# A change to a kernel

A Trainium2 kernel in raw Bass. Each change is traced through the code before it is run; then its result is given, and at the end why.

## The inputs

From the reference program:

~~~python
kernel_name = 'mk_adj_ffn_d2_adj_256_98c791'
~~~

The reference program's inputs, by name, type and shape:

~~~text
x: float32 [64, 256, 256]
adj: float32 [64, 256, 256]
nodemask: float32 [64, 256]
L0_gnn_W: float32 [256, 256]
L0_gnn_b: float32 [256]
L0_ffn_sW1: float32 [256, 256]
L0_ffn_sb1: float32 [256]
L0_ffn_sW2: float32 [256, 128]
L0_ffn_sb2: float32 [128]
L0_ffn_sW3: float32 [128, 256]
L0_ffn_sb3: float32 [256]
L0_ffn_eW1: float32 [4, 256, 128]
L0_ffn_eb1: float32 [4, 128]
L0_ffn_eW2: float32 [4, 128, 64]
L0_ffn_eb2: float32 [4, 64]
L0_ffn_eW3: float32 [4, 64, 256]
L0_ffn_eb3: float32 [4, 256]
L0_ffn_gW: float32 [256, 4]
L0_ffn_gb: float32 [4]
L1_gnn_W: float32 [256, 256]
L1_gnn_b: float32 [256]
L1_ffn_router_w: float32 [8, 256]
L1_ffn_w1: float32 [8, 256, 256]
L1_ffn_b1: float32 [8, 256]
L1_ffn_w2: float32 [8, 256, 256]
L1_ffn_b2: float32 [8, 256]
~~~

## The kernel

This version passes the check below. Parts that the changes do not touch are left out, as marked.

~~~python
from contextlib import ExitStack
import numpy as np
import concourse.bass as bass
from concourse import mybir
fp32 = mybir.dt.float32
f32r = mybir.dt.float32r
bf16 = mybir.dt.bfloat16
i32 = mybir.dt.int32
ALU = mybir.AluOpType
ACT = mybir.ActivationFunctionType
AX = mybir.AxisListType
P = 128
GRAPHS, N, D = 64, 256, 256
TOK = GRAPHS * N
T = 4
PT = T * P
PAIRS = GRAPHS // 2
RING = 4
KD = D // P
E0, E1 = 4, 8
# ... lines 21 to 23 left out
ROW = D + 4
CAP = TOK + P
NJ = TOK // P + E1
TILES = 2 * NJ
R = 2 * E1
# ... lines 29 to 31 left out
C_REV8, C_REV4, C_CAP, C_TOK, C_J, C_PAD = 514, 522, 526, 526 + R, 530 + R, 530 + R + NJ
C_POW = C_PAD + ROW
C_ALL = C_POW + PACK
def constants():
# ... lines 36 to 48 left out
    c[:, C_CAP:C_CAP + R] = np.tile(CAP * np.arange(E1), 2)
    c[:, C_TOK:C_TOK + T] = P * np.arange(T)[None, :] + p[:, None]
    c[:, C_J:C_J + NJ] = P * np.arange(NJ)
# ... lines 52 to 61 left out
SPLIT = {j for j, _ in JOBS if j[:2] in ("xT", "AT", "T0", "T1", "S1", "S2", "E1") and not j.startswith("xT3")}
# ... lines 63 to 78 left out
LOW_ROW = 32
def build(nc, a, out):
    routed = [nc.dram_tensor(f"routed{r}", (E1 * CAP + E1 * P, ROW), fp32, kind="Internal").ap() for r in range(2)]
    bias_parts = nc.dram_tensor("bias_parts", (2, 2 * E1, D), fp32, kind="Internal").ap()
    ctx = ExitStack()
    with ctx:
        def sem(name):
            return ctx.enter_context(nc.semaphore(name))
        def keep(name, shape, dt=fp32, stack=ctx):
            return stack.enter_context(nc.sbuf_tensor(name, shape, dt))
        cst = keep("cst", [P, C_ALL])
        ones_r = keep("ones_r", [P, PT], f32r)
        id_r = keep("id_r", [P, P], f32r)
        sel_r = keep("sel_r", [P, 2 * P], f32r)
        tri_b = keep("tri_b", [P, P], bf16)
        ones_b = keep("ones_b", [P, P], bf16)
        w0h = keep("w0h", [P, W0_COLS], f32r)
        w0l = keep("w0l", [P, W0_COLS], f32r)
        brow = keep("brow", [P, B0_COLS], f32r)
        o_bias = keep("o_bias", [P, D], f32r)
        eb2 = keep("eb2", [P, 2])
        rW = keep("rW", [P, KD, E1])
        gb = keep("gb", [P, E0])
        gWp = keep("gWp", [P, KD, 2 * E0], f32r)
# ... lines 103 to 113 stand in the diff
        btmp = keep("btmp", [P, B0_COLS], f32r, stage_stack)
        ostage = keep("ostage", [16, D], fp32, stage_stack)
        ohi = keep("ohi", [16, D], f32r, stage_stack)
        olo = keep("olo", [16, D], f32r, stage_stack)
        otmp = keep("otmp", [16, D], fp32, stage_stack)
        mb_stage = keep("mb_stage", [2 * E1, D], fp32, stage_stack)
        mb_hi = keep("mb_hi", [2 * E1, D], f32r, stage_stack)
        mb_lo = keep("mb_lo", [2 * E1, D], f32r, stage_stack)
        stage_stack.close()
        A = ExitStack()
        def ka(name, shape, dt=fp32):
            return keep(name, shape, dt, A)
        xnY = ka("xnY", [P, T, D])
        xThY, xTlY = ka("xThY", [P, KD, PT], f32r), ka("xTlY", [P, KD, PT], f32r)
# ... lines 128 to 134 stand in the diff
        ATl = [ka(f"ATl_{s}", [P, 2, 2, N], f32r) for s in range(RING)]
        junk = ka("junk", [P, T, N], bf16)
# ... lines 137 to 144 stand in the diff
        ef = ka("ef", [P, 2, PT])
        cbT = ka("cbT", [P, PT], f32r)
        cb = ka("cb", [P, T, 16], f32r)
        st = {q: ka("st" + q, [P, T, 6]) for q in "0123"}
        mv = {q: ka("mv" + q, [P, T, 2]) for q in "0123"}
        vp = {q: ka("vp" + q, [P, 16]) for q in "0123"}
        rs = {q: ka("rs" + q, [P, 16]) for q in "0123"}
        deg, dz, nz = ka("deg", [P, T]), ka("dz", [P, T]), ka("nz", [P, T])
        dsc = [ka(f"dsc_{s}", [P, 3, T]) for s in range(RING)]
        ch = {n: ka("ch_" + n, [P, 2 * T, E1]) for n in ("lg", "key", "ex", "pr", "r1", "oh1", "r2", "oh2", "msk", "w", "c")}
        cs = {n: ka("cs_" + n, [P, 2 * T]) for n in ("m", "s", "rs", "a", "b", "m2", "s2", "rs2")}
# ... lines 156 to 162 stand in the diff
        tab_f = keep("tab_f", [P, 2 * TILES], fp32, C)
        packs_i = keep("packs_i", [P, TILES // PACK], i32, C)
        packs_f = keep("packs_f", [P, TILES // PACK], fp32, C)
        def kc(name, shape, dt=fp32):
            return keep(name, shape, dt, C)
        WC = 2 * KD * D
        b1r = kc("b1r", [P, 2 * E1 * D], f32r)
        U, UT, V2 = 8, 2, 2
        UNITS = TILES // UT
        LONG = 2 * U
# ... lines 173 to 187 stand in the diff
        hf = [kc(f"hf_{v}", [P, UT * D]) for v in range(V2)]
# ... lines 189 to 195 stand in the diff
        hi_done = [sem(f"hi_done{b}") for b in range(8)]
        bank_free = [sem(f"bank_free{b}") for b in range(8)]
        w_loaded, w_hi, w_ready = sem("w_loaded"), sem("w_hi"), sem("w_ready")
        mb_kept = sem("mb_kept")
        bias_loaded, o_copied = sem("bias_loaded"), sem("o_copied")
        misc = sem("setup_steps")
        x_loaded, adj_loaded = [sem(f"x_loaded{s}") for s in range(RING)], [sem(f"adj_loaded{s}") for s in range(2)]
        deg_ready = sem("deg_ready")
        var_ready = {q: sem("var_ready" + q) for q in "0123"}
        rstd_ready = {q: sem("rstd_ready" + q) for q in "0123"}
        xn_ready = {q: sem("xn_ready" + q) for q in "0123"}
        nb_steps = sem("power_steps")
        scale_ready = sem("scale_ready")
        x1_ready, x3_ready, x3_summed = sem("x1_ready"), sem("x3_ready"), sem("x3_summed")
        shift_ready, exp_ready, diff_ready, exp2_ready, cb_ready = (sem(s) for s in ("shift_ready", "exp_ready", "diff_ready", "exp2_ready", "cb_ready"))
        gh_ready, gl_ready = sem("gh_ready"), sem("gl_ready")
        mask_ready, idx_ready = sem("mask_ready"), sem("idx_ready")
        choice_steps, dz_ready = sem("choice_steps"), sem("dz_ready")
# ... lines 214 to 219 stand in the diff
        mw_loaded = [sem(f"mw_loaded{h}") for h in range(4)]
        slot_used = sem("slot_used")
        g_loaded = [sem(f"g_loaded{u}") for u in range(U)]
        returned = [sem(f"returned{u}") for u in range(U)]
        rows_full, gT_hi, gT_lo = sem("rows_full"), sem("gT_hi"), sem("gT_lo")
# ... lines 225 to 231 stand in the diff
            turn, a_turn, first = n
            return first * per + k if a_turn == 0 else turn * (a_turn * per) + (first * per + k)
        def ago(n, d):
            return n[0], n[1], n[2] - d
        def slot(n, ring=RING):
            return n[2] % ring
        def rows_of(n, per, count):
            return bass.ds(val(n, per, 0), count)
        def w0(half, name, lo, cols):
            c0, _ = W0[name]
            return (w0h, w0l)[half][:, c0 + lo:c0 + lo + cols]
# ... lines 243 to 246 left out
        def loaded(engine, table, first, count, most):
            return nc.values_load_multi_w_load_instructions(table[0:1, bass.ds(first, count)], engines=(engine,), min_val=0, max_val=most)[1]
        STEPS = PAIRS + RING - 1
        FIRST = RING
        TURNS = (PAIRS - 1 - FIRST) // RING
        def over_steps(eng, step):
# ... lines 253 to 257 left out
            for k in range(FIRST + TURNS * RING, STEPS):
# ... lines 259 to 266 left out
        def active(n):
            return n[1] != 0 or 0 <= n[2] < PAIRS
        def starts(n):
            return n[2] + 1 < PAIRS if n[1] == 0 else True
        MIXED, LAST = HALF_UNIT // LONG, UNITS // LONG
        SPLIT_AT = HALF_UNIT - MIXED * LONG
        def over_units(eng, unit, second=lambda: None):
            with eng.Fori(0, MIXED) as j:
                for u in range(LONG):
                    unit(j, u, 0)
            for u in range(SPLIT_AT):
                unit(MIXED, u, 0)
            second()
            for u in range(SPLIT_AT, LONG):
                unit(MIXED, u, 1)
            with eng.Fori(MIXED + 1, LAST) as j:
                for u in range(LONG):
                    unit(j, u, 1)
            for u in range(UNITS - LAST * LONG):
                unit(LAST, u, 1)
# ... lines 287 to 295 left out
        def _(sp):
# ... lines 297 to 315 left out
            def load(n):
                rows = rows_of(n, PT, PT)
                sp.dma_start(x[slot(n)][:, :, :], a["x"][rows, :].rearrange("(t p) f -> p t f", p=P)).then_inc(x_loaded[slot(n)], 16)
            def load_adj(n):
                rows = rows_of(n, PT, PT)
                sp.dma_start(adj[slot(n, 2)][:, :, :], a["adj"][rows, :].rearrange("(t p) f -> p t f", p=P)).then_inc(adj_loaded[slot(n, 2)], 16)
            fillers = cst[:, C_PAD:C_PAD + ROW]
            sp.wait_ge(w_loaded, 16 * 16)
            sp.wait_ge(misc, 16)
            for r in range(2):
                for e in range(E1):
                    sp.dma_start(routed[r][E1 * CAP + e * P:E1 * CAP + (e + 1) * P, :], fillers).then_inc(padded, 16)
            sp.wait_ge(mb_steps, 1)
            for i, part in enumerate((mb_hi, mb_lo)):
                sp.dma_start(bias_parts[i], part[:, :].bitcast(fp32)).then_inc(mb_kept, 16)
            def load_experts():
                last, quarter = (None, 0, PAIRS - 1), E1 // 4
                sp.wait_ge(bank_free[BANK["M1g1"]], val(last, USES[BANK["M1g1"]], USE["M1g1"] + 1))
                for h in range(4):
                    experts = mstage[:, h * quarter * WC:(h + 1) * quarter * WC].rearrange("p (e w k n) -> p e w k n", e=quarter, w=2, k=KD)
                    for w, name in enumerate(("w1", "w2")):
                        for e in range(quarter):
                            sp.dma_start(experts[:, e, w, :, :], kp(a[name][h * quarter + e])).then_inc(mw_loaded[h], 16)
            def step(k):
                d, nxt = ago(k, 3), ago(k, -1)
                if k[1] == 0 and k[2] == STEPS - 1:
# ... lines 342 to 344 left out
                        sp.wait_ge(bank_full[BANK["ATg1"]], val(ago(k, 1), USES[BANK["ATg1"]], USE["ATg1"]))
                        hold(sp)
                        sp.wait_ge(deg_ready, val(ago(k, 1), 1, 1))
                        hold(sp)
                    load_adj(nxt)
                if active(d):
                    sp.wait_ge(x3_summed, val(d, 1, 1))
                    hold(sp)
                    sp.dma_start(out[rows_of(d, PT, PT), :].rearrange("(t p) f -> p t f", p=P), xo[:, :, :]).then_inc(x3_stored, 16)
                if starts(k):
# ... lines 355 to 379 stand in the diff
        def _(act):
            def freed(job, n, ins):
                ins.then_inc(bank_free[BANK[job]], 1)
            def full(job, n):
                act.wait_ge(bank_full[BANK[job]], val(n, USES[BANK[job]], USE[job]))
            def high(job, n, dst, func=ACT.Copy):
                full(job, n)
                nc.scalar.activation(dst, ps[BANK[job]][:, :], func).then_inc(hi_done[BANK[job]], 1)
            def high_scaled(job, n, dst, gph, d):
                full(job, n)
                for i in range(2):
                    t = 2 * gph + i
                    ins = nc.scalar.activation(dst[:, t, :], ps[BANK[job]][:, i * D:(i + 1) * D], ACT.Copy, scale=d[:, t:t + 1])
# ... lines 393 to 408 left out
            def degrees(n):
                act.wait_ge(adj_loaded[slot(n, 2)], adj_value(n))
                for t in range(T):
                    ins = nc.scalar.activation(junk[:, t, :], adj[slot(n, 2)][:, t, :], ACT.Copy, accum_out=deg[:, t:t + 1])
                ins.then_inc(deg_ready, 1)
            def lead_rows(n):
                for i in range(KD):
                    high(f"xT0k{i}", n, xThA[:, i, :])
            def lead_adj(n):
                for q in range(2):
                    high(f"ATg{q}", n, ATh[slot(n)][:, q, :, :].rearrange("p a b -> p (a b)"))
            def router_in(n, i):
# ... lines 421 to 429 stand in the diff
                    lead_rows(a)
                    lead_adj(a)
                if A:
                    act.wait_ge(scale_ready, val(a, 1, 1))
                    high_scaled("T0g0", a, ThA, 0, dsc[slot(a)][:, 0, :])
                if B:
                    for i in range(KD):
                        high(f"xT1k{i}", b, xThB[:, i, :])
                if D_:
                    router_in(d, 0)
                if A:
                    high_scaled("T0g1", a, ThA, 1, dsc[slot(a)][:, 0, :])
                if D_:
                    router_in(d, 1)
                if starts(k):
                    degrees(nxt)
                if C_:
                    norm(c, "2", x[slot(c)], xnY)
# ... lines 448 to 456 stand in the diff
                if C_:
                    for i in range(KD):
                        high(f"xT2k{i}", c, xThY[:, i, :])
                if B:
                    for i in range(2):
                        high(f"E1e{i}", b, hh[:, 2 + i, :], ACT.Relu)
                    high("S2", b, s2h[:, :], ACT.Relu)
# ... lines 464 to 469 stand in the diff
                if B:
                    high("E1e2", b, hh[:, 0, :], ACT.Relu)
                    expert_out(0, b)
                    high("E1e3", b, hh[:, 1, :], ACT.Relu)
                if starts(k):
                    norm(nxt, "0", x[slot(nxt)], xnA)
                if B:
                    full("CBT", b)
                    nc.scalar.activation(cbT[0:16, :], ps[BANK["CBT"]][0:16, :], ACT.Copy).then_inc(bank_free[BANK["CBT"]], 1)
                if C_:
                    for q in range(2):
                        conv_out(f"M1g{q}", c, xnY, q, dsc[slot(c)][:, 2, :])
                if B:
                    expert_out(1, b)
                    for i in range(2):
                        act.wait_ge(bank_free[BANK[f"G{i}"]], val(b, USES[BANK[f"G{i}"]], USE[f"G{i}"] + 1))
                        nc.scalar.activation(gh[:, i, :], ef[:, i, :], ACT.Copy).then_inc(gh_ready, 1)
                if starts(k):
                    lead_rows(nxt)
                if A:
                    norm(a, "1", x[slot(a)], xnB)
                if starts(k):
                    lead_adj(nxt)
                if C_:
                    act.wait_ge(scattered[slot(c, 2)], scatter_value(c))
                    norm(c, "3", x[slot(c)], pay[slot(c, 2)])
            rows = bass.ds(0, PT)
# ... lines 497 to 499 left out
            for row in (0, LOW_ROW):
                for name, src in (("g0", a["g0b"]), ("g1", a["g1b"]), ("sb1", a["sb1"]), ("eb1", a["eb1"]), ("sb2", a["sb2"])):
                    flat = src if len(src.shape) == 1 else src.rearrange("e n -> (e n)")
                    n = flat.shape[0]
                    act.dma_start(bstage[row:row + 1, B0[name]:B0[name] + n], flat.rearrange("(a n) -> a n", a=1)).then_inc(bias_loaded, 16)
            for r0 in (0, 4, 8):
                act.dma_start(ostage[r0:r0 + 4, :], a["eb3"]).then_inc(bias_loaded, 16)
            for r0 in (12, 13):
                act.dma_start(ostage[r0:r0 + 1, :], a["sb3"].rearrange("(a n) -> a n", a=1)).then_inc(bias_loaded, 16)
            for b in range(2):
                act.dma_start(eb2[:, b:b + 1], a["eb2"].rearrange("e (g a) -> (e g) a", a=1)[b * P:(b + 1) * P, :]).then_inc(bias_loaded, 16)
            act.dma_start(gb[:, :], a["gb"].rearrange("(a n) -> a n", a=1).to_broadcast([P, E0])).then_inc(bias_loaded, 16)
            for w, name in enumerate(("b1", "b2")):
                act.dma_start(mb_stage[w * E1:(w + 1) * E1, :], a[name]).then_inc(bias_loaded, 16)
            degrees((None, 0, 0))
            act.wait_ge(w_loaded, 16 * 16)
            for i in range(4):
                cols = slice(i * W0_COLS // 4, (i + 1) * W0_COLS // 4)
# ... lines 518 to 528 stand in the diff
                act.wait_ge(rows_full, n + 1)
                nc.scalar.activation(gTh[v][:, :], ps[v][:, :], ACT.Copy).then_inc(gT_hi, 1)
            def gelu(t, u, later):
                n, v = unit_of(t, u, later), (u + later) % V2
                act.wait_ge(hid_full, n + 1)
                nc.scalar.activation(hf[v][:, :], ps[2 + v][:, :], ACT.Gelu).then_inc(hf_ready, 1)
            def hidden_high(t, u):
                n, v = unit_of(t, u), u % V2
                act.wait_ge(hidT_full, n + 1)
                nc.scalar.activation(hTh[v][:, :], ps[4 + v][:, :], ACT.Copy).then_inc(hT_hi, 1)
            def weighted(t, u):
# ... lines 540 to 543 left out
                for i in range(UT):
                    ins = nc.scalar.activation(ysb[u % U][:, i, :], ps[6 + v][:, i * D:(i + 1) * D], ACT.Copy, scale=wsel[u % U][:, i, 0:1])
# ... lines 546 to 556 left out
            over_units(act, unit)
        @block.vector
        def _(dve):
            V = nc.vector
            def low(job, n, dst, hi, op=None):
                dve.wait_ge(hi_done[BANK[job]], val(n, HI_USES[BANK[job]], HI_USE[job]))
                bank = ps[BANK[job]]
                if op is None:
                    ins = V.tensor_tensor(dst, bank[:, :], hi, ALU.subtract)
                else:
                    ins = V.scalar_tensor_tensor(out=dst, in0=bank[:, :], scalar=0.0, in1=hi, op0=op, op1=ALU.subtract)
                ins.then_inc(bank_free[BANK[job]], 1)
            def low_scaled(job, n, dst, hi, gph, d):
                dve.wait_ge(hi_done[BANK[job]], val(n, HI_USES[BANK[job]], HI_USE[job]))
                for i in range(2):
                    t = 2 * gph + i
                    ins = V.scalar_tensor_tensor(out=dst[:, t, :], in0=ps[BANK[job]][:, i * D:(i + 1) * D], scalar=d[:, t:t + 1],
                                                 in1=hi[:, t, :].bitcast(fp32), op0=ALU.mult, op1=ALU.subtract)
# ... lines 575 to 601 left out
            def choices(b, d, B, D_):
# ... lines 603 to 610 left out
                F = slice(None)
                if B:
# ... lines 613 to 629 left out
                after(V.tensor_reduce(cs["m"][:, :], ch["lg"][:, :, :], axis=AX.X, op=ALU.max))
                settle()
                after(V.tensor_tensor(ch["r1"][:, :, :], ch["lg"][:, :, :], b8(cs["m"][:, :]), ALU.subtract))
# ... lines 633 to 638 left out
                after(V.tensor_reduce(cs["a"][:, :], ch["r1"][:, :, :], axis=AX.X, op=ALU.max))
# ... lines 640 to 645 left out
                after(V.tensor_reduce(cs["m2"][:, :], ch["r1"][:, :, :], axis=AX.X, op=ALU.max))
# ... lines 647 to 653 left out
                after(V.tensor_reduce(cs["b"][:, :], ch["r1"][:, :, :], axis=AX.X, op=ALU.max))
                dve.wait_ge(exp_ready, val(b, 1, 1))
                after(V.reduce_sum(cs["s"][:, :], ch["ex"][:, :, :], axis=AX.X))
# ... lines 657 to 662 left out
                if D_:
                    V.tensor_copy(mb[:, :, 0:E1], ch["oh1"][:, T:2 * T, :])
                    V.tensor_copy(mb[:, :, E1:R], ch["oh2"][:, T:2 * T, :]).then_inc(mask_ready, 1)
# ... lines 666 to 668 left out
                V.tensor_tensor(ch["w"][:, 0:T, :], ch["pr"][:, 0:T, :], cs["rs"][:, 0:T].unsqueeze(2).to_broadcast([P, T, E1]), ALU.subtract)\
# ... lines 670 to 674 left out
                after(V.reduce_sum(cs["s2"][:, :], ch["w"][:, :, :], axis=AX.X))
# ... lines 676 to 684 left out
                if B:
# ... lines 686 to 689 left out
                    V.tensor_tensor(cb[:, :, 8:12], ch["c"][:, 0:T, 0:E0], cb[:, :, 0:4].bitcast(fp32), ALU.subtract).then_inc(cb_ready, 1)
# ... lines 691 to 694 left out
                if D_:
# ... lines 696 to 699 left out
                    after(V.reduce_sum(pay[s][:, :, D:D + 1], rt["q1"][:, :, :], axis=AX.X))
                    after(V.reduce_sum(pay[s][:, :, D + 1:D + 2], rt["q2"][:, :, :], axis=AX.X))
                    after(V.tensor_copy(pay[s][:, :, D + 2:ROW], tok[:, :].unsqueeze(2).to_broadcast([P, T, 2])))
# ... lines 703 to 705 left out
                    after(V.tensor_tensor(rt["pos"][:, :, :], ps[BANK[job]][:, 0:T * R].rearrange("p (t e) -> p t e", t=T),
                                          base[:, :].unsqueeze(1).to_broadcast([P, T, R]), ALU.add))
                    settle()
                    after(V.tensor_tensor(rt["q1"][:, :, :], rt["pos"][:, :, 0:E1], ch["oh1"][:, T:2 * T, :], ALU.mult))
                    after(V.tensor_tensor(rt["q2"][:, :, :], rt["pos"][:, :, E1:R], ch["oh2"][:, T:2 * T, :], ALU.mult))
                    V.tensor_tensor(base[:, :], ps[BANK[job]][:, T * R:(T + 1) * R], base[:, :], ALU.add).then_inc(bank_free[BANK[job]], 1)
                    after(V.tensor_scalar(tok[:, :], tok[:, :], float(PT), None, ALU.add))
                    yield
                    settle()
                    after(V.reduce_sum(idx_f[:, 0, :], rt["q1"][:, :, :], axis=AX.X))
                    after(V.reduce_sum(idx_f[:, 1, :], rt["q2"][:, :, :], axis=AX.X))
                    settle()
                    V.tensor_copy(idx[s][:, :, :], idx_f[:, :, :]).then_inc(idx_ready, 1)
                else:
                    V.sem_inc(choice_steps, 11)
                    k[0] += 11
                assert k[0] == CHOICE_STEPS, k[0]
            def lead_rows(n):
                for i in range(KD):
                    low(f"xT0k{i}", n, xTlA[:, i, :], xThA[:, i, :].bitcast(fp32))
            def lead_adj(n):
# ... lines 727 to 735 stand in the diff
                    lead_rows(a)
                    lead_adj(a)
                if A:
                    low_scaled("T0g0", a, TlA, ThA, 0, dsc[slot(a)][:, 0, :])
                if B:
                    for i in range(KD):
                        low(f"xT1k{i}", b, xTlB[:, i, :], xThB[:, i, :].bitcast(fp32))
                if C_:
                    stats(c, "2", x[slot(c)])
                if A:
                    low_scaled("T0g1", a, TlA, ThA, 1, dsc[slot(a)][:, 0, :])
                if B:
# ... lines 748 to 756 left out
                for i in range(2):
                    if B:
# ... lines 759 to 764 left out
                if B:
# ... lines 766 to 771 left out
                for i in range(2):
                    if B:
# ... lines 774 to 783 left out
                if B:
                    for i in range(2):
                        job = f"G{i}"
# ... lines 787 to 789 left out
                    for i in range(2):
                        dve.wait_ge(gh_ready, val(b, 2, i + 1))
                        V.tensor_tensor(gl[:, i, :], ef[:, i, :], gh[:, i, :].bitcast(fp32), ALU.subtract).then_inc(gl_ready, 1)
# ... lines 793 to 799 left out
                if B:
# ... lines 801 to 811 left out
            V.memset(minus_half[:, :], -0.5)
# ... lines 813 to 818 left out
            V.memset(otmp[:, :], 1.0).then_inc(dve_setup, 1)
            dve.wait_ge(dve_setup, 1)
            V.memset(cb[:, :, 12:14].bitcast(fp32), 1.0)
            V.memset(ones_r[:, :].bitcast(fp32), 1.0).then_inc(dve_setup, 1)
            dve.wait_ge(dve_setup, 2)
# ... lines 824 to 827 left out
            V.tensor_copy(base[:, :], cst[:, C_CAP:C_CAP + R])
            V.tensor_copy(tok[:, :], cst[:, C_TOK:C_TOK + T])
            dve.wait_ge(mask_turned, 1)
            V.tensor_copy(mask_cols[:, :], ps[0][:, 0:P]).then_inc(dve_setup, 1)
            dve.wait_ge(dve_setup, 3)
# ... lines 833 to 840 left out
            V.tensor_copy(brow[:, :], bstage[:, :]).then_inc(dve_setup, 1)
            V.tensor_copy(ohi[:, :], ostage[:, :])
            V.tensor_copy(mb_hi[:, :], mb_stage[:, :]).then_inc(dve_setup, 1)
            dve.wait_ge(dve_setup, 5)
            V.tensor_tensor(mb_lo[:, :], mb_stage[:, :], mb_hi[:, :].bitcast(fp32), ALU.subtract).then_inc(mb_steps, 1)
            V.tensor_copy(btmp[LOW_ROW:LOW_ROW + 1, :], brow[LOW_ROW:LOW_ROW + 1, :].bitcast(fp32)).then_inc(dve_setup, 1)
            V.tensor_tensor(olo[:, :], ostage[:, :], ohi[:, :].bitcast(fp32), ALU.subtract).then_inc(dve_setup, 1)
            dve.wait_ge(dve_setup, 7)
            V.tensor_tensor(brow[LOW_ROW:LOW_ROW + 1, :], bstage[LOW_ROW:LOW_ROW + 1, :], btmp[LOW_ROW:LOW_ROW + 1, :].bitcast(fp32), ALU.subtract)
            V.tensor_scalar(otmp[:, :], ohi[:, :].bitcast(fp32), cst[0:16, C_MH:C_MH + 1], None, ALU.mult)
            V.memset(o_bias[:, :].bitcast(fp32), 0.0).then_inc(dve_setup, 1)
            dve.wait_ge(dve_setup, 8)
            V.scalar_tensor_tensor(out=o_bias[0:16, :], in0=olo[:, :].bitcast(fp32), scalar=cst[0:16, C_ML:C_ML + 1], in1=otmp[:, :],
                                   op0=ALU.mult, op1=ALU.add)
            for i in range(4):
                dve.wait_ge(w_hi, i + 1)
                cols = slice(i * W0_COLS // 4, (i + 1) * W0_COLS // 4)
                V.tensor_tensor(w0l[:, cols], stage[:, cols], w0h[:, cols].bitcast(fp32), ALU.subtract).then_inc(w_ready, 1)
# ... lines 859 to 863 left out
            dve.wait_ge(idx_ready, PAIRS)
            k = [0]
            def b_step(ins):
                k[0] += 1
                ins.then_inc(b_steps, 1)
                dve.wait_ge(b_steps, k[0])
            V.tensor_copy(cnt_i[:, 0:R], base[:, :]).then_inc(counts_ready, 1)
            dve.wait_ge(counts_ready, 1)
            b_step(V.tensor_tensor(cnt_f[:, 0:R], base[:, :], cst[:, C_CAP:C_CAP + R], ALU.subtract))
            b_step(V.tensor_scalar(cnt_f[:, 0:R], cnt_f[:, 0:R], float(P - 1), None, ALU.add))
            b_step(V.tensor_copy(cnt_i[:, R:2 * R], cnt_f[:, 0:R]))
            b_step(V.tensor_scalar(cnt_i[:, 2 * R:3 * R], cnt_i[:, R:2 * R], 7, None, ALU.logical_shift_right))
            b_step(V.tensor_copy(cnt_f[:, R:2 * R], cnt_i[:, 2 * R:3 * R]))
            b_step(V.tensor_scalar(cnt_f[:, R:2 * R], cnt_f[:, R:2 * R], float(P), None, ALU.mult))
            b_step(V.tensor_copy(cnt_f[:, 2 * R:3 * R], cnt_f[:, R:2 * R]))
            rows_to = cnt_f[:, 2 * R:3 * R].rearrange("p (r e) -> p r e", r=2)
            for e in range(1, E1):
                b_step(V.tensor_tensor(rows_to[:, :, e:e + 1], rows_to[:, :, e:e + 1], rows_to[:, :, e - 1:e], ALU.add))
# ... lines 882 to 888 stand in the diff
                firsts, experts = (tab_f[:, h * TILES + r * NJ:h * TILES + (r + 1) * NJ] for h in range(2))
                b_step(V.reduce_sum(firsts, jumps[:, :, :], axis=AX.X))
                b_step(V.reduce_sum(experts, ends_before[:, :, 0:E1 - 1], axis=AX.X))
                b_step(V.tensor_tensor(firsts, firsts, cst[:, C_J:C_J + NJ], ALU.add))
                eight = lambda ap: ap.rearrange("p (j i) -> p j i", i=PACK)
                mine = slice(r * NJ // PACK, (r + 1) * NJ // PACK)
                b_step(V.tensor_tensor(eight(experts), eight(experts), cst[:, C_POW:C_POW + PACK].unsqueeze(1).to_broadcast([P, NJ // PACK, PACK]), ALU.mult))
                b_step(V.reduce_sum(packs_f[:, mine], eight(experts), axis=AX.X))
# ... lines 897 to 907 stand in the diff
                dve.wait_ge(gT_hi, n + 1)
                V.tensor_tensor(gTl[v][:, :], ps[v][:, :], gTh[v][:, :].bitcast(fp32), ALU.subtract).then_inc(gT_lo, 1)
            def hidden_low(t, u):
                n, v = unit_of(t, u), u % V2
                dve.wait_ge(hT_hi, n + 1)
                V.tensor_tensor(hTl[v][:, :], ps[4 + v][:, :], hTh[v][:, :].bitcast(fp32), ALU.subtract).then_inc(hT_lo, 1)
            def select(t, u, r):
                n = unit_of(t, u)
                q = u % U
                dve.wait_ge(returned[q], slot_rows(t, u))
# ... lines 918 to 929 left out
            over_units(dve, unit)
        @block.gpsimd
        def _(pool):
            G = nc.gpsimd
            for s in range(2):
                pool.dma_start(idx_credit[:, 2 * s:2 * s + 2], a["consts"][:, 0:2]).then_inc(scattered[s], 2 * T * 16)
            for u in range(U):
                pool.dma_start(idx_credit[:, 4 + 2 * u:6 + 2 * u], a["consts"][:, 0:2]).then_inc(returned[u], UT * 16)
            pool.wait_ge(dve_setup, 3)
            G.sem_inc(x3_stored, 16)
            def power(n, q, cols):
                per = 2 if q == "0" else 1
                pool.wait_ge(var_ready[q], val(n, per, per))
                G.tensor_tensor(rs[q][:, 0:cols], vp[q][:, 0:cols], minus_half[:, 0:cols], ALU.pow).then_inc(pow_ready[q], 1)
                pool.wait_ge(pow_ready[q], val(n, 1, 1))
                G.tensor_tensor(rs[q][:, 12:16], vp[q][:, 12:16], rs[q][:, 0:T], ALU.mult).then_inc(rstd_ready[q], 1)
            def residual(n, name, add, ready):
                for q in range(2):
                    job = f"{name}g{q}"
                    pool.wait_ge(bank_free[BANK[job]], val(n, USES[BANK[job]], USE[job] + 1))
                    half = lambda b: b[:, 2 * q:2 * q + 2, :].rearrange("p a b -> p (a b)")
                    G.tensor_tensor(half(x[slot(n)]), half(x[slot(n)]), half(add), ALU.add).then_inc(ready, 1)
            def send(n):
# ... lines 953 to 958 stand in the diff
                                             in_=pay[s][:, t, :], in_offset=None).then_inc(scattered[s], 16)
            def step(k):
                a, b, c, d, e, nxt = k, ago(k, 1), ago(k, 2), ago(k, 3), ago(k, 4), ago(k, -1)
                A, B, C_, D_ = active(a), active(b), active(c), active(d)
                if k[1] == 0 and k[2] == 0:
                    power(a, "0", 12)
                if C_:
                    power(c, "2", T)
                if D_:
                    pool.wait_ge(xn_ready["3"], val(d, 1, 1))
                    pool.wait_ge(x3_stored, val(d, 16, 16))
                    G.tensor_tensor(xo[:, :, :], x[slot(d)][:, :, :], pay[slot(d, 2)][:, :, 0:D], ALU.add).then_inc(x3_summed, 1)
                if active(e):
                    send(e)
                if A:
                    residual(a, "M0", xnA, x1_ready)
                if starts(k):
                    power(nxt, "0", 12)
                if A:
                    power(a, "1", T)
                if C_:
# ... lines 980 to 987 stand in the diff
                hold(pool)
                for i in range(UT):
                    G.indirect_dma_start(out=out, out_offset=bass.IndirectOffsetOnAxis(ap=isel[u % U][:, i, 0:1], axis=0),
                                         in_=ysb[u % U][:, i, :], in_offset=None, bounds_check=TOK - 1, oob_is_err=False,
                                         compute_op=ALU.add).then_inc(returned[u % U], 16)
            def all_returned():
                for u in range(U):
                    turns = HALF_UNIT // U + (1 if u < HALF_UNIT % U else 0)
                    pool.wait_ge(returned[u], (turns + 1) * UT * 16)
            over_units(pool, send_back, all_returned)
        @block.tensor
        def _(pe):
# ... lines 1000 to 1011 left out
            def W(name, lo, cols):
                return w0(0, name, lo, cols), w0(1, name, lo, cols)
# ... lines 1014 to 1020 left out
            def linear(n, name, xt, h, l, w, bias, graphs=range(2)):
                if 0 in graphs:
                    read_out(f"{xt}k1", n)
                for q in graphs:
                    job = f"{name}g{q}"
                    free(job, n)
                    for i in range(2):
# ... lines 1028 to 1030 left out
                        for k in range(KD):
                            cols = slice(t * P, (t + 1) * P)
                            ins = mm3(o, (h[:, k, cols], l[:, k, cols]), W(w, k * D, D), False, k == KD - 1)
                    filled(job, ins)
            def conv(n, s, name, h, l, loops, graphs=range(2)):
                for q in graphs:
                    job = f"{name}g{q}"
                    free(job, n)
                    for i in range(2):
                        o = ps[BANK[job]][:, i * D:(i + 1) * D]
                        for jb in range(2):
                            cols = slice(i * P, (i + 1) * P)
                            ins = mm3(o, (ATh[s][:, q, jb, cols], ATl[s][:, q, jb, cols]), (h[:, 2 * q + jb, :], l[:, 2 * q + jb, :]),
# ... lines 1044 to 1048 left out
            def dense(n, job, weights, rights, bias):
# ... lines 1050 to 1053 left out
                for k, (w, x_) in enumerate(zip(weights, rights)):
                    ins = mm3(o, w, x_, bias is None and k == 0, k == len(weights) - 1)
                filled(job, ins)
            def experts_in(n, i):
                e_blocks = [W("eW1", i * D + k * EH1, EH1) for k in range(KD)]
                dense(n, f"E1e{i}", e_blocks, [(xThB[:, k, :], xTlB[:, k, :]) for k in range(KD)], B0["eb1"] + i * EH1)
# ... lines 1060 to 1076 left out
            def step(k):
                a, b, c, d, nxt = k, ago(k, 1), ago(k, 2), ago(k, 3), ago(k, -1)
                A, B, C_, D_ = active(a), active(b), active(c), active(d)
# ... lines 1080 to 1084 left out
                if B:
                    pe.wait_ge(xn_ready["1"], val(b, 1, 1))
                    transposes(b, "xT1", xnB)
                if D_:
                    pe.wait_ge(xn_ready["3"], val(d, 1, 1))
                    transposes(d, "xT3", pay[slot(d, 2)], (0,))
                if A:
                    linear(a, "T0", "xT0", xThA, xTlA, "g0", "g0", (1,))
                if D_:
                    transposes(d, "xT3", pay[slot(d, 2)], (1,))
                if B:
# ... lines 1096 to 1099 left out
                    for t in range(T):
                        o = ps[BANK[job]][:, t * 2 * E0:(t + 1) * 2 * E0]
                        for i in range(KD):
                            cols = slice(t * P, (t + 1) * P)
                            mm(o, xThB[:, i, cols], gWp[:, i, :], start=(i == 0), stop=False)
                            ins = mm(o[:, 0:E0], xTlB[:, i, cols], gWp[:, i, 0:E0], start=False, stop=(i == KD - 1))
                    filled(job, ins)
                    xT = [(xThB[:, i, :], xTlB[:, i, :]) for i in range(KD)]
                    for m in range(2):
                        dense(b, f"S1m{m}", [W("sW1", i * D + m * P, P) for i in range(KD)], xT, B0["sb1"] + m * P)
                if D_:
                    job = "RL"
                    free(job, d)
                    for t in range(T):
                        for i in range(KD):
                            ins = mm(ps[BANK[job]][:, t * E1:(t + 1) * E1], xT3[:, i, t * P:(t + 1) * P], rW[:, i, :], start=(i == 0), stop=(i == KD - 1))
# ... lines 1116 to 1121 left out
                if B:
# ... lines 1123 to 1127 left out
                if B:
# ... lines 1129 to 1131 left out
                if D_:
                    job = "POS"
                    pe.wait_ge(mask_ready, val(d, 1, 1))
                    free(job, d)
                    bank = ps[BANK[job]]
                    mm(bank[:, 0:R], tri_b[:, :], mb[:, 0, :], start=True, stop=True)
                    mm(bank[:, R:(T + 1) * R], ones_b[:, :], mb[:, 0, :].unsqueeze(1).to_broadcast([P, T, R]), start=True, stop=False)
                    mm(bank[:, R:T * R], tri_b[:, :], mb[:, 1:T, :], start=False, stop=False)
                    for u in range(1, T):
                        ins = mm(bank[:, (u + 1) * R:(T + 1) * R], ones_b[:, :], mb[:, u, :].unsqueeze(1).to_broadcast([P, T - u, R]), start=False, stop=(u == T - 1))
# ... lines 1142 to 1144 left out
                if B:
# ... lines 1146 to 1153 left out
                if B:
                    experts_mid(b, 1)
                    read_out("CBT", b)
                    for i in range(2):
                        job = f"G{i}"
                        free(job, b)
                        filled(job, mm(ps[BANK[job]][:, :], sel_r[:, i * P:(i + 1) * P], cbT[:, :], start=True, stop=True))
                if starts(k):
                    lead_rows(nxt)
                    if not B:
                        lead_adj(nxt)
                if B:
                    for i in range(2):
                        if i == 1 and starts(k):
                            lead_adj(nxt)
                        parts = [(q, ps[BANK[f"O1g{q}"]][:, i * D:(i + 1) * D], slice((2 * q + i) * P, (2 * q + i + 1) * P)) for q in range(2)]
                        for q, o, cols in parts:
                            if i == 0:
                                free(f"O1g{q}", b)
                            mm(o, cbT[:, cols], o_bias[:, :], start=True, stop=False)
                            mm3(o, (s2h[:, cols], s2l[:, cols]), W("sW3", 0, D), False, False)
                        for e in range(2):
                            if i == 0:
                                pe.wait_ge(gl_ready, val(b, 2, e + 1))
                            for q, o, cols in parts:
                                ins = mm3(o, (gh[:, e, cols], gl[:, e, cols]), W("eW3", e * D, D), False, e == 1)
# ... lines 1180 to 1186 left out
            pe.wait_ge(table_ready, 1)
# ... lines 1188 to 1199 left out
            def product(bank, w, h, l, experts, full, between=None):
                kept = None
                for i, e in enumerate(experts):
# ... lines 1203 to 1205 left out
                    mm(o, ones_r[:, 0:P], b1r[:, bass.ds(e * D + w * E1 * D, D)], start=True, stop=False)
                    for k in range(KD):
                        cols = slice((i * KD + k) * P, (i * KD + k + 1) * P)
                        c = bass.ds(e * WC + (w * KD + k) * D, D)
                        ins = mm3(o, (h[:, cols], l[:, cols]), (w1h[:, c], w1l[:, c]), False, k == KD - 1)
# ... lines 1211 to 1247 left out
            pe.wait_ge(mw_ready, 4)
# ... lines 1249 to 1252 left out
            over_units(pe, unit)
# ... lines 1254 to 1275 left out
~~~

## The check

Each version is built for the chip and then run in the instruction-level simulator with its race detector on. The run must end, and the outputs must be finite and agree with the reference within bounds. A version can fail by a data race, a semaphore race, a deadlock, NaN or inf, wrong values, a read of memory that it has not written, or a refusal by the build. The simulator fills memory that was never written with NaN and refuses most reads of bytes that still belong to an earlier tile. The race detector takes semaphore waits and drains, with what follows from them, as order. Queue order serves between TensorE's matmuls and transposes, except in the row-tile case below; on another engine it does not order a compute instruction's write after an earlier compute instruction's read, whatever the distance. It also counts as data races, when nothing orders them, two engines on one PSUM bank and 32-partition quadrant, reads included; two matmuls from different row tiles of one tiling mode into one bank and quadrant; and two Pool instructions in which different Q7 cores both read or both write the same 16 partitions, the cores being counted from each operand's start partition. A wait on an engine's compute instruction covers its earlier compute instructions. Most reads of SBUF or PSUM bytes last written under another tensor's name are refused, padding included.

## Change 1, to the kernel above

~~~diff
--- before.py
+++ after.py
@@ -103,11 +103,14 @@
         base = keep("base", [P, R])
         tok = keep("tok", [P, T])
         minus_half = keep("minus_half", [P, 16])
+        warm = keep("warm", [P, 1])
         mask_rows = keep("mask_rows", [P, P])
         mask_cols = keep("mask_cols", [P, P])
         idx_credit = keep("idx_credit", [P, 4 + 16])
         cnt_i = keep("cnt_i", [P, 3 * R], i32)
         cnt_f = keep("cnt_f", [P, 4 * R])
+        pay = [keep(f"pay_{s}", [P, T, ROW]) for s in range(2)]
+        idx = [keep(f"idx_{s}", [P, 2, T], i32) for s in range(2)]
         stage_stack = ExitStack()
         stage = keep("stage", [P, W0_COLS], fp32, stage_stack)
         bstage = keep("bstage", [P, B0_COLS], fp32, stage_stack)
@@ -128,7 +131,8 @@
         ThY, TlY = ka("ThY", [P, T, D], f32r), ka("TlY", [P, T, D], f32r)
         xT3 = ka("xT3", [P, KD, PT])
         xo = ka("xo", [P, T, D])
-        pay = [ka(f"pay_{s}", [P, T, ROW]) for s in range(2)]
+        xnB = ka("xnB", [P, T, D])
+        xThB, xTlB = ka("xThB", [P, KD, PT], f32r), ka("xTlB", [P, KD, PT], f32r)
         x = [ka(f"x_{s}", [P, T, D]) for s in range(RING)]
         adj = [ka(f"adj_{s}", [P, T, N]) for s in range(2)]
         ATh = [ka(f"ATh_{s}", [P, 2, 2, N], f32r) for s in range(RING)]
@@ -137,8 +141,6 @@
         xnA = ka("xnA", [P, T, D])
         xThA, xTlA = ka("xThA", [P, KD, PT], f32r), ka("xTlA", [P, KD, PT], f32r)
         ThA, TlA = ka("ThA", [P, T, D], f32r), ka("TlA", [P, T, D], f32r)
-        xnB = ka("xnB", [P, T, D])
-        xThB, xTlB = ka("xThB", [P, KD, PT], f32r), ka("xTlB", [P, KD, PT], f32r)
         hh, hl = ka("hh", [P, 4, PT], f32r), ka("hl", [P, 4, PT], f32r)
         gh, gl = hh[:, 2:4, :], hl[:, 2:4, :]
         s2h, s2l = ka("s2h", [P, PT], f32r), ka("s2l", [P, PT], f32r)
@@ -156,7 +158,6 @@
         rt = {n: ka("rt_" + n, [P, T, c]) for n, c in (("pos", R), ("q1", E1), ("q2", E1))}
         mb = ka("mb", [P, T, R], bf16)
         idx_f = ka("idx_f", [P, 2, T])
-        idx = [ka(f"idx_{s}", [P, 2, T], i32) for s in range(2)]
         A.close()
         C = ExitStack()
         tab_i = keep("tab_i", [P, 2 * TILES], i32, C)
@@ -173,15 +174,6 @@
         HALF_UNIT = NJ // UT
         wsel = [kc(f"wsel_{u}", [P, UT, 2]) for u in range(U)]
         isel = [kc(f"isel_{u}", [P, UT, 2], i32) for u in range(U)]
-        S = ExitStack()
-        keep("leaving", [P, 8 * E1 * P], fp32, S)
-        mstage = keep("mstage", [P, E1 * WC], fp32, S)
-        w1h = keep("w1h", [P, E1 * WC], f32r, S)
-        B = ExitStack()
-        scratch = [[keep(n, [P, NJ, E1], fp32, B) for n in ("ends_before_0", "jumps_0")]]
-        B.close()
-        w1l = keep("w1l", [P, E1 * WC], f32r, S)
-        S.close()
         g = [kc(f"g_{u}", [P, UT, ROW]) for u in range(U)]
         gTh = [kc(f"gTh_{v}", [P, UT * D], f32r) for v in range(V2)]
         gTl = [kc(f"gTl_{v}", [P, UT * D], f32r) for v in range(V2)]
@@ -189,7 +181,10 @@
         hTh = [kc(f"hTh_{v}", [P, UT * D], f32r) for v in range(V2)]
         hTl = [kc(f"hTl_{v}", [P, UT * D], f32r) for v in range(V2)]
         ysb = [kc(f"ysb_{u}", [P, UT, D]) for u in range(U)]
-        scratch.append([kc(n, [P, NJ, E1]) for n in ("ends_before_1", "jumps_1")])
+        w1l = kc("w1l", [P, E1 * WC], f32r)
+        mstage = w1l[:, :].bitcast(fp32)
+        w1h = kc("w1h", [P, E1 * WC], f32r)
+        scratch = [kc(n, [P, NJ, E1]) for n in ("ends_before", "jumps")]
         C.close()
         ps = [ctx.enter_context(nc.psum_tensor(f"bank{b}", [P, 512], fp32)) for b in range(8)]
         bank_full = [sem(f"bank_full{b}") for b in range(8)]
@@ -214,6 +209,7 @@
         pow_ready = {q: sem("pow_ready" + q) for q in "0123"}
         st_ready, mv_ready = {q: sem("st_ready" + q) for q in "0123"}, {q: sem("mv_ready" + q) for q in "0123"}
         scattered = [sem(f"scattered{s}") for s in range(2)]
+        last_scattered = [sem(f"last_scattered{r}") for r in range(2)]
         x3_stored = sem("x3_stored")
         counts_ready, padded, table_ready = sem("counts_ready"), sem("padded"), sem("table_ready")
         m_loaded, mw_hi, mw_ready = sem("m_loaded"), sem("mw_hi"), sem("mw_ready")
@@ -225,7 +221,8 @@
         hid_full, hf_ready = sem("hid_full"), sem("hf_ready")
         hidT_full, hT_hi, hT_lo = sem("hidT_full"), sem("hT_hi"), sem("hT_lo")
         out_full, y_ready, sel_ready = sem("out_full"), sem("y_ready"), sem("sel_ready")
-        dve_setup, act_steps, a_done, m_clear, b_steps, mb_steps = (sem(n) for n in ("dve_setup", "act_steps", "a_done", "m_clear", "b_steps", "mb_steps"))
+        dve_setup, act_steps, a_done, b_steps, mb_steps = (sem(n) for n in ("dve_setup", "act_steps", "a_done", "b_steps", "mb_steps"))
+        b1_clear = sem("b1_clear")
         mask_turned, mask_loaded, held = sem("mask_turned"), sem("mask_loaded"), sem("held")
         block = ctx.enter_context(nc.Block())
         def val(n, per, k):
@@ -355,25 +352,32 @@
                     load(nxt)
             over_steps(sp, step)
             sp.wait_ge(counts_ready, 1)
-            for r in range(2):
+            def fill_up(r):
                 for row in loaded(mybir.EngineType.SP, cnt_i, r * E1, E1, E1 * CAP):
                     sp.dma_start(routed[r][bass.ds(row, P), :], fillers).then_inc(padded, 16)
-            for s in range(2):
-                sp.wait_ge(scattered[s], (PAIRS // 2 + 1) * 2 * T * 16)
+            fill_up(0)
+            sp.wait_ge(scattered[0], (PAIRS // 2 + 1) * 2 * T * 16)
+            sp.wait_ge(scattered[1], PAIRS // 2 * 2 * T * 16)
+            sp.wait_ge(last_scattered[0], T * 16)
             sp.wait_ge(x3_stored, (PAIRS + 1) * 16)
             sp.sem_inc(a_done, 1)
-            sp.wait_ge(m_clear, 1)
             sp.wait_ge(mb_kept, 2 * 16)
-            for i, row in enumerate((0, LOW_ROW)):
+            sp.wait_ge(b1_clear, 1)
+            for i, row in enumerate((0, 1)):
                 sp.dma_start(b1r[row:row + 1, :].bitcast(fp32), bias_parts[i].rearrange("(a e) n -> a (e n)", a=1)).then_inc(m_loaded, 16)
-            sp.wait_ge(padded, 2 * R * 16)
+            sp.wait_ge(padded, (R + E1) * 16)
             def load_unit(t, u, r):
                 sp.wait_ge(slot_used, t * LONG + (u + 1))
                 hold(sp)
                 for i, row in enumerate(loaded(mybir.EngineType.SP, tab_i, t * (LONG * UT) + u * UT, UT, E1 * CAP + (E1 - 1) * P)):
                     sp.dma_start(g[u % U][:, i, :], routed[r][bass.ds(row, P), :]).then_inc(g_loaded[u % U], 16)
+            def second_rank():
+                fill_up(1)
+                sp.wait_ge(padded, 2 * R * 16)
+                sp.wait_ge(last_scattered[1], T * 16)
+                sp.wait_ge(table_ready, 2)
             sp.wait_ge(table_ready, 1)
-            over_units(sp, load_unit, lambda: sp.wait_ge(table_ready, 2))
+            over_units(sp, load_unit, second_rank)
             for u in range(U):
                 sp.wait_ge(returned[u], (UNITS // U + 1) * UT * 16)
         @block.scalar
@@ -421,9 +425,15 @@
                 job = f"xT3k{i}"
                 full(job, n)
                 nc.scalar.activation(xT3[:, i, :], ps[BANK[job]][:, :], ACT.Copy).then_inc(bank_free[BANK[job]], 1)
+            def weights_high(h):
+                quarter = E1 // 4
+                act.wait_ge(mw_loaded[h], 16 * 2 * quarter)
+                cols = slice(h * quarter * WC, (h + 1) * quarter * WC)
+                nc.scalar.activation(w1h[:, cols], mstage[:, cols], ACT.Copy).then_inc(mw_hi, 1)
             def step(k):
                 a, b, c, d, nxt = k, ago(k, 1), ago(k, 2), ago(k, 3), ago(k, -1)
                 A, B, C_, D_ = active(a), active(b), active(c), active(d)
+                last = k[1] == 0 and k[2] == STEPS - 1
                 if k[1] == 0 and k[2] == 0:
                     act.wait_ge(x_loaded[0], 16)
                     norm(a, "0", x[0], xnA)
@@ -448,9 +458,14 @@
                 if B:
                     for m in range(2):
                         high(f"S1m{m}", b, hh[:, m, :], ACT.Relu)
+                if last:
+                    weights_high(0)
+                    weights_high(1)
                 if B or D_:
                     act.wait_ge(shift_ready, val(b, 1, 1))
                     nc.scalar.activation(ch["ex"][:, :, :], ch["key"][:, :, :], ACT.Exp).then_inc(exp_ready, 1)
+                if last:
+                    weights_high(2)
                 if A:
                     for q in range(2):
                         conv_out(f"M0g{q}", a, xnA, q, dsc[slot(a)][:, 0, :])
@@ -464,6 +479,9 @@
                 if B or D_:
                     act.wait_ge(diff_ready, val(b, 1, 1))
                     nc.scalar.activation(ch["pr"][:, 0:T, :], ch["w"][:, 0:T, :], ACT.Exp).then_inc(exp2_ready, 1)
+                if last:
+                    weights_high(3)
+                    nc.scalar.activation(warm[:, :], minus_half[:, 0:1], ACT.Gelu)
                 if C_:
                     for q in range(2):
                         high_scaled(f"T1g{q}", c, ThY, q, dsc[slot(c)][:, 1, :])
@@ -518,11 +536,6 @@
                 nc.scalar.activation(w0h[:, cols], stage[:, cols], ACT.Copy).then_inc(w_hi, 1)
             act.wait_ge(mb_kept, 2 * 16)
             over_steps(act, step)
-            quarter = E1 // 4
-            for h in range(4):
-                act.wait_ge(mw_loaded[h], 16 * 2 * quarter)
-                cols = slice(h * quarter * WC, (h + 1) * quarter * WC)
-                nc.scalar.activation(w1h[:, cols], mstage[:, cols], ACT.Copy).then_inc(mw_hi, 1)
             act.sem_inc(y_ready, V2)
             def rows_high(t, u, later):
                 n, v = unit_of(t, u, later), (u + later) % V2
@@ -727,9 +740,17 @@
                 flat = lambda t, q: t[slot(n)][:, q, :, :].rearrange("p a b -> p (a b)")
                 for q in range(2):
                     low(f"ATg{q}", n, flat(ATl, q), flat(ATh, q).bitcast(fp32))
+            def weights_low(h):
+                quarter = E1 * WC // 4
+                dve.wait_ge(mw_hi, h + 1)
+                cols = slice(h * quarter, (h + 1) * quarter)
+                V.tensor_tensor(w1l[:, cols], mstage[:, cols], w1h[:, cols].bitcast(fp32), ALU.subtract).then_inc(mw_ready, 1)
             def step(k):
                 a, b, c, d, nxt = k, ago(k, 1), ago(k, 2), ago(k, 3), ago(k, -1)
                 A, B, C_, D_ = active(a), active(b), active(c), active(d)
+                if k[1] == 0 and k[2] == STEPS - 1:
+                    V.memset(b1r[:, :].bitcast(fp32), 0.0).then_inc(b1_clear, 1)
+                    weights_low(0)
                 chain = choices(b, d, B, D_) if B or D_ else iter(())
                 go = lambda: next(chain, None)
                 if k[1] == 0 and k[2] == 0:
@@ -882,7 +903,7 @@
             b_step(V.tensor_scalar(cnt_f[:, 3 * R:4 * R], cnt_f[:, R:2 * R], -1.0, float(CAP), ALU.mult, ALU.add))
             jump = cnt_f[:, 3 * R:4 * R].rearrange("p (r e) -> p r e", r=2)
             def make_table(r):
-                ends_before, jumps = scratch[r]
+                ends_before, jumps = scratch
                 b_step(V.tensor_tensor(ends_before[:, :, :], cst[:, C_J:C_J + NJ].unsqueeze(2).to_broadcast([P, NJ, E1]),
                                        rows_to[:, r, :].unsqueeze(1).to_broadcast([P, NJ, E1]), ALU.is_ge))
                 b_step(V.tensor_tensor(jumps[:, :, :], ends_before[:, :, :], jump[:, r, :].unsqueeze(1).to_broadcast([P, NJ, E1]), ALU.mult))
@@ -897,11 +918,8 @@
                 V.tensor_copy(packs_i[:, mine], packs_f[:, mine])
                 V.tensor_copy(tab_i[:, r * NJ:(r + 1) * NJ], firsts).then_inc(table_ready, 1)
             make_table(0)
-            quarter = E1 * WC // 4
-            for h in range(4):
-                dve.wait_ge(mw_hi, h + 1)
-                cols = slice(h * quarter, (h + 1) * quarter)
-                V.tensor_tensor(w1l[:, cols], mstage[:, cols], w1h[:, cols].bitcast(fp32), ALU.subtract).then_inc(mw_ready, 1)
+            for h in range(1, 4):
+                weights_low(h)
             V.sem_inc(slot_used, U)
             def rows_low(t, u, later):
                 n, v = unit_of(t, u, later), (u + later) % V2
@@ -953,6 +971,12 @@
                 pool.wait_ge(idx_ready, val(n, 1, 1))
                 hold(pool)
                 s = slot(n, 2)
+                if n[1] == 0 and n[2] == PAIRS - 1:
+                    for i in range(2):
+                        for t in range(T):
+                            G.indirect_dma_start(out=routed[i], out_offset=bass.IndirectOffsetOnAxis(ap=idx[s][:, i, t:t + 1], axis=0),
+                                                 in_=pay[s][:, t, :], in_offset=None).then_inc(last_scattered[i], 16)
+                    return
                 for t in range(T):
                     for i in range(2):
                         G.indirect_dma_start(out=routed[i], out_offset=bass.IndirectOffsetOnAxis(ap=idx[s][:, i, t:t + 1], axis=0),
@@ -980,8 +1004,6 @@
                     residual(c, "M1", xnY, x3_ready)
                     power(c, "3", T)
             over_steps(pool, step)
-            pool.wait_ge(mask_ready, PAIRS)
-            G.memset(b1r[:, :].bitcast(fp32), 0.0).then_inc(m_clear, 1)
             send((None, 0, PAIRS - 1))
             def send_back(t, u, r):
                 pool.wait_ge(y_ready, unit_of(t, u) + (V2 + 1))
~~~

### Trace

1. The hunks in order.
 - Setup: `warm` is added. `pay` and `idx` move from stack A to the persistent stack.
 - Stack A: `xnB`, `xThB`, `xTlB` move to just behind `xo`.
 - Stack C: S and B go. `w1l`, `mstage` (a view of `w1l`), `w1h` and one pair of scratch tensors follow `ysb`.
 - Semaphores: `last_scattered` and `b1_clear` are added, `m_clear` goes.
 - SP: `fill_up(0)` runs before the first half and `fill_up(1)` at the split. The bias rows become 0 and 1, behind `b1_clear`.
 - ACT: `weights_high` runs inside the last step, and a Gelu writes `warm`.
 - DVE: at the start of the last step, memset of `b1r` and `weights_low(0)`. The other three follow `make_table(0)`.
 - Pool: the last send goes rank by rank. The `mask_ready` wait and the `b1r` memset are gone.

2. Which work is live in the last step? PAIRS = 32 and RING = 4, so STEPS = 35 and the last step is 34. There a = 34, b = 33 and c = 32 are inactive, and d = 31 is active. Live for d are `xT3`, `xo`, `x`, `pay`, `idx`, `ch`, `cs`, `rt`, `mb` and `idx_f`, beside persistent ones such as `base` and `tok`. The Y, A and B sets are finished.

3. Layout of A, in bytes per partition from its base. Each [P, 1024] fp32 tensor takes 4096.
 - `xnY` 0–4096, `xThY` and `xTlY` to 12288, `ThY` and `TlY` to 20480.
 - `xT3` 20480–24576, `xo` to 28672, `xnB` to 32768, `xThB` and `xTlB` to 40960.
 - `x` to 57344, `adj` to 65536, `ATh` to 81920, `ATl` to 98304, `junk` to 100352.
 - `xnA` to 104448, `xThA` and `xTlA` to 112640, `ThA` and `TlA` to 120832.
 - `hh` and `hl` to 137216, `s2h` and `s2l` to 141312, `ef` to 145408, `cbT` to 147456, then small ones.

4. Layout of C, which opens where A opened because A is closed first. NJ = 128 + 8 = 136 and TILES = 272.
 - `tab_i` and `tab_f` take 2176 each, to 4352. The two `packs` tensors take 136 each if PACK is 8 (its line is left out), to 4648 with the padding between them.
 - `b1r` is [P, 4096] f32r, 16384 bytes, behind padding again: 4672–21056.
 - `wsel` and `isel` with their padding to about 21568, `g` to 38208, `gTh` and `gTl` to 46400, `hf` to 50496, `hTh` and `hTl` to 58688, `ysb` to 75072.
 - `w1l` to 107840, `w1h` to 140608, scratch to 149312.

5. Do the early weight loads hit live data? `mstage` at 75072–107840 covers the end of `ATh`, all of `ATl`, `junk` and `xnA`, and part of `xThA`. The load waits for `bank_free` of M1g1 for pair 31, which follows the last reads of `ATh` and `ATl`. The A set had its last use in step 31. `w1h` at 107840–140608 covers `ThA`, `TlA`, `hh`, `hl` and part of `s2h`/`s2l`, last used for pair 31: `ThA` and `TlA` in step 31, the others in step 32. It stays clear of `x` and `xo`, so this closes.

6. Does the early memset of `b1r` hit live data? It covers 4672–21056, and the Y set ends at 20480. The last 576 bytes are the first 144 floats of `xT3[:, 0, :]`. Ignoring the `packs` tensors entirely, the end would still be 4352 + 16384 = 20736, past 20480, so the overlap does not depend on PACK or on padding.

7. Who touches `xT3` in step 34? `router_in(d, 0)` on ACT is `nc.scalar.activation(xT3[:, i, :], ps[BANK[job]][:, :], ACT.Copy)`, writing all 512 columns of k = 0. PE then reads `xT3[:, i, t * P:(t + 1) * P]` for RL. Columns 0 to 143 are in t = 0 and the start of t = 1.

8. Is anything ordering `V.memset(b1r[:, :].bitcast(fp32), 0.0).then_inc(b1_clear, 1)` against that write? It is the first DVE instruction of step 34. `b1_clear` is waited on only by SP, after its steps. ACT waits for the bank filled by PE's transposes of `pay`, which wait for `xn_ready["3"]`, incremented in ACT's step 33. The bank for xT3 must be free; any DVE read freeing it for this use comes before DVE's step 34. The next DVE instruction waits for `mw_hi` 1, but the memset lies before that wait. So neither the ACT write nor the PE read is ordered with the memset.

9. Did the removed block close this? The old clear stood on Pool behind `pool.wait_ge(mask_ready, PAIRS)`. The mask of pair 31 comes after its logits were read from RL, hence after PE read `xT3`. That wait went with the block and nothing takes its place. The memset streams 4096 elements at one per cycle at 0.96 GHz, about 4.3 µs, while PE and ACT begin step 34. Whichever lands first, a write/write pair is unordered.

10. Can `weights_low(0)` hang? ACT reaches `weights_high(0)` after `router_in(d, 1)`, which needs PE transposes but no DVE work of step 34 on the printed lines. `mw_loaded[0]` waits for 4 DMAs, 64, matching `16 * 2 * quarter` = 64. No cycle shows.

11. Counts. Slot 0 sends 16 pairs plus the credit, 17 × 128. Slot 1 sends 15 plus the credit, 16 × 128, matching `PAIRS // 2 * 2 * T * 16`. `last_scattered` gets T × 16 for each rank. `padded` reaches (16 + 8) × 16 before half one and 32 × 16 before half two. `load_unit` for rank 1 waits for both. These agree.

12. Bias rows: rows 0 and 1 of `b1r` are written after `b1_clear`, and the other rows are zero, so `ones_r[:, 0:P]` over all rows gives hi plus lo. `warm` is written only, from `minus_half`, which is set up earlier. Both are legal.

13. Space: `pay` and `idx` leave A and are added below it, so the A phase grows only by `warm`. C plus these, about 157 KB, stays under A plus these.

14. Weighing: the counts, weight loads and scatter split close. The `b1r` clear crosses 576 bytes of live `xT3` with no wait on any schedule. The forecast is a data race between the DVE memset and ACT's write of `xT3`, with PE's read next in line.

Verdict before the run: it fails with a data race (chance of passing: 7 in 100).

### Result

The version failed with a data race.

~~~text
RaceCondition: Single-core race (core 0)
WRITE(xT3) without proper synchronization with prior op WRITE(b1r) which is DVE instruction #3850, but this WRITE is only synchronized with DVE instructions through #3849.
Prior Instruction I-7542 : DVE Memset out=[dt.float32@b1r_set:[[4096, 128], [1, 4096]]] mode=Const constant=0  update:S[b1_clear]++1
Current Instruction I-3967 : ACT Activation wait:S[bank_full6]>=125 out=[dt.float32@xT3_set:[[1024, 128], [1, 512]]] in=[dt.float32@bank6_set:[[512, 128], [1, 512]], 0, 1, 0] func=ActivationFunctionType.Copy  update:S[bank_free6]++1
~~~

## Trying a fix

Steps 6 to 8 found this fault: the prior op, DVE #3850, is the `b1r` memset with `b1_clear`; the current op is `router_in` writing `xT3`, synchronized only through #3849. One repair is to keep `b1r` off `xT3`; opening stack C with it does, and keeps the early clear.

~~~diff
--- before.py
+++ after.py
@@ -161,4 +161,5 @@
         A.close()
         C = ExitStack()
+        b1r = keep("b1r", [P, 2 * E1 * D], f32r, C)
         tab_i = keep("tab_i", [P, 2 * TILES], i32, C)
         tab_f = keep("tab_f", [P, 2 * TILES], fp32, C)
@@ -168,5 +169,4 @@
             return keep(name, shape, dt, C)
         WC = 2 * KD * D
-        b1r = kc("b1r", [P, 2 * E1 * D], f32r)
         U, UT, V2 = 8, 2, 2
         UNITS = TILES // UT
~~~

`b1r` now takes 0–16384, inside the Y set that ends at 20480. Newly covered is `xnY`, last read by Pool's `residual` in step 33; DVE's left-out `stats` for norm 3 likely waits for `x3_ready` first. The tables move onto `TlY` and the start of `xT3`, but are written only after `idx_ready`, hence after RL. Later tensors and the total stay put. A second fault in the early weight work, hidden so far, is the larger risk. Chance of passing: 85 in 100.

The patched version passed the check.

By the layout the overlap of `b1r` with `xT3` is gone, and the run shows neither the race nor a second fault; the patched version was not run on a chip. The patch cures the fault, adds no wait and keeps the early clear. "Newly covered is `xnY`" is incomplete: by step 4's layout, with PACK taken as 8, the first 576 bytes of `xThY` are newly covered too. The forecast guessed at the left-out `stats` wait; the pass agrees with it but does not print it.

## Why change 1 failed

The rule is the check's: accesses by two engines to the same bytes, at least one of them a write, need a wait or a drain, or what follows from one, between them. Before the change, `pool.wait_ge(mask_ready, PAIRS)` gave that order.

A chip would be exposed too, since its engines run unsynchronized (the Trainium skill's architecture page). A late memset zeroes router inputs. A late ACT write leaves values in the last 144 columns of `b1r`, part of expert 7's second bias, and the product with `ones_r` sums all rows. The wrong values themselves were not run.

The trace in hindsight. The trace's forecast was right, and for the right cause. Steps 6 to 9 decided it. The message confirms the write pair; PE's read as a further conflict stays likely. Step 12 is false for the failing version in "the other rows are zero": in the reported order ACT writes after the memset and leaves `xT3` values in those rows' last 144 columns. Steps 5, 8 and 10 lean partly on left-out waits. The message settles step 8 for the ACT write. It leaves steps 5 and 10, and the scatter split, undecided; the patched version keeps these lines and passed. Step 5's list for `w1h` is also incomplete: by the layout of step 3 it covers the end of `xThA` and all of `xTlA` too, which belong to the finished A set.

To carry over. When a clear of a reused buffer moves from behind a late wait into a step that still runs, add up both layouts in bytes to the very end. For each tensor under any part of the buffer, its last few hundred bytes included, look for what orders the clear after that tensor's last use.
